# A change to a kernel

A Trainium2 kernel in raw Bass. Each change is traced through the code before it is run; then its result is given, and at the end why.

## The inputs

From the reference program:

~~~python
kernel_name = 'mk_adj_resnorm_d2_adj_r2_d7da6c'
~~~

The reference program's inputs, by name, type and shape:

~~~text
x: float32 [128, 64, 384]
adj: float32 [128, 64, 64]
L0_gnn_wq: float32 [384, 384]
L0_gnn_bq: float32 [384]
L0_gnn_wk: float32 [384, 384]
L0_gnn_bk: float32 [384]
L0_gnn_wv: float32 [384, 384]
L0_gnn_bv: float32 [384]
L0_gnn_wo: float32 [384, 384]
L0_gnn_bo: float32 [384]
L0_gnn_w1: float32 [384, 1536]
L0_gnn_b1: float32 [1536]
L0_gnn_w2: float32 [1536, 384]
L0_gnn_b2: float32 [384]
L0_gnn_alpha1: float32 [384]
L0_gnn_gamma1: float32 [384]
L0_gnn_alpha2: float32 [384]
L0_gnn_gamma2: float32 [384]
L1_gnn_Wq: float32 [384, 384]
L1_gnn_Wk: float32 [384, 384]
L1_gnn_Wv: float32 [384, 384]
L1_gnn_bv: float32 [384]
L1_gnn_Wo: float32 [384, 384]
L1_gnn_bo: float32 [384]
~~~

## The kernel

This version passes the check below. Parts that the changes do not touch are left out, as marked.

~~~python
from contextlib import ExitStack
import concourse.bass as bass
from concourse import mybir
F32 = mybir.dt.float32
F32R = mybir.dt.float32r
ALU = mybir.AluOpType
ACT = mybir.ActivationFunctionType
AX_X = mybir.AxisListType.X
P = 128
GRAPHS, NODES, D = 128, 64, 384
TOKENS = GRAPHS * NODES
TILES = 2
GROUP = TILES * P
GB = GROUP // NODES
NG = TOKENS // GROUP
# ... lines 16 to 41 left out
def layer0(nc, block, sem, x, xT, adj, w, next_w, x2, x2T, next_x, scratch, shared):
    VW = DH0 + 1
    VE = H0 // 2 * VW
    S = H0 * NODES
    ROWS, WHOLE, PART = 4, 32, DH0 - 32
    with ExitStack() as ctx:
        def sb(name, shape, dt=F32):
            return ctx.enter_context(nc.sbuf_tensor(name, shape, dt))
        A = [ctx.enter_context(nc.psum_tensor(f"a_bank{i}", [P, 512], F32)) for i in range(3)]
        PV_BANK = (ctx.enter_context(nc.psum_tensor("a_bank3", [P, 512], F32)), A[2])
# ... lines 52 to 57 stand in the diff
        attn_W = shared["W"]
        for n in ("wq", "wk", "wv", "wo"):
            W[n] = attn_W[n]
        rows = {n: sb(f"a_{n}", [P, D]) for n in ("bo", "alpha1", "gamma1", "b2", "alpha2", "gamma2")}
        bv = sb("a_bv", [P, D])
        mask = sb("a_mask", [P, 2])
        bq, bk, b1 = sb("a_bq", [P, KT]), sb("a_bk", [P, KT]), sb("a_b1", [P, FC])
        bq_raw, bk_raw, one_row = sb("a_bq_raw", [P, KT]), sb("a_bk_raw", [P, KT]), sb("a_one", [P, 1])
        half, eps_rms, eps_ln = (shared[n] for n in ("half", "eps_rms", "eps_ln"))
        sizes = [("x_bo", TILES * D), ("x_res", TILES * D),
                 ("q", KT * GROUP), ("k", 4 * GROUP), ("unused", GB * VE), ("v_nat", TILES * 2 * VE),
# ... lines 69 to 74 left out
        xt_raw, turned_raw = shared["xt_raw"][:], v["ctx"]
        spare = shared["qk"][:].rearrange("p m n -> p (m n)")
# ... lines 77 to 88 left out
        xt = shared["xt"]
        ctx_t = [sb(f"a_ctxt_{s}", [P, KT, GROUP], F32R) for s in ("hi", "lo")]
        x1_t = [sb(f"a_x1t_{s}", [P, KT, GROUP], F32R) for s in ("hi", "lo")]
# ... lines 92 to 114 left out
        w_lo, bias_set, xt_lo, k_done, x1t_lo, v_done, hid_lo, biased, maxed, shifted, rden_done, ctx_done = (
            sem(n) for n in ("w_lo", "bias_set", "xt_lo", "k_done", "x1t_lo", "v_done", "hid_lo", "biased", "maxed",
                             "shifted", "rden_done", "ctx_done"))
        ctxt_lo, y1_done, x1_scaled, x1_done, y2_done, z_scaled, z_done, mean_done, x2_done, res_done = (
            sem(n) for n in ("ctxt_lo", "y1_done", "x1_scaled", "x1_done", "y2_done", "z_scaled", "z_done",
# ... lines 120 to 170 left out
        last = {}
# ... lines 172 to 176 left out
        def _(sp):
# ... lines 178 to 183 left out
            def load_x(g):
                if isinstance(g, int) and g == 1:
                    sp.wait_ge(x1_stored, 16 * N_TURNED)
                wait(sp, y1_done, TILES * g)
# ... lines 188 to 204 left out
            def store_blocks(src, dst, t, stored):
                for s in range(P // 32):
                    sp.dma_start(dst[P // 32 * t + s], src[32 * s:32 * s + 32, t, :].rearrange("p (m c) -> p m c", m=4)).then_inc(
                        stored, 16)
# ... lines 209 to 217 left out
            def load_x1t(g):
                sp.wait_ge(x1_stored, 16 * N_TURNED * (g + 1))
                sp.dma_start(x1t_raw(g), scratch["x1t"]).then_inc(x1t_loaded, 16)
# ... lines 221 to 233 left out
            def load_late():
                for name in ("alpha2", "gamma2"):
                    load_row(rows[name], name, late_loaded)
                for name in ("bo", "bv"):
                    load_row(shared[name], name + "1", late_loaded)
# ... lines 239 to 260 left out
            def load_next_x(n):
# ... lines 262 to 264 left out
                else:
                    sp.wait_ge(shared["next_xt_lo"], n)
                    sp.wait_ge(x2t_stored, 16 * N_TURNED * (NG - 3))
                sp.dma_start(xt_raw, next_x[n]).then_inc(shared["next_xt_loaded"], 16)
            def step(g, new=True, nxt=True, back=True, ffn=True):
                b, f, e = g - 1, g - 2, g - 3
                if nxt:
                    load_xt(g + 1)
                if new:
                    for t in range(TILES):
                        swap_v(g, t)
                if back:
                    for t in range(TILES):
                        store_ctx(b, t)
                if nxt:
                    load_adj(g + 1)
                if back:
                    load_ctxt(b)
                if new:
                    for t in range(TILES):
                        store_p(g, t)
                    load_pt(g)
                if new and not nxt:
                    load_next(0)
                    load_next_x(0)
                    load_next(1)
                if new:
                    load_x(g)
                if back and not new:
                    load_next(2)
                    load_next(3)
# ... lines 296 to 308 stand in the diff
                    load_res(f)
            def begin():
                load_xt(0)
                for i in range(WK + 1):
                    load_piece(sp, pieces[i], w_loaded[i], by_block=False)
                for dst, name in ((bq_raw, "bq"), (bk_raw, "bk"), (shared["ident"], "ident")):
# ... lines 315 to 350 left out
                load_x1t(0)
# ... lines 352 to 366 left out
                load_x1t(1)
# ... lines 368 to 371 left out
            with sp.Fori(4, NG - 1) as g:
                step(g)
            step(NG - 1, nxt=False)
            step(NG, new=False, nxt=False)
            step(NG + 1, new=False, nxt=False, back=False)
# ... lines 377 to 379 left out
            last["sync"] = store_last
        @block.tensor
        def _(pe):
            def mm3(out, lhs, rhs, first, last):
                for n, (a, b) in enumerate(((0, 0), (1, 0), (0, 1))):
                    r = pe.matmul(out, lhs[a], rhs[b], start=first and n == 0, stop=last and n == 2)
                return r
            QK = ((("wk", 1), ("wk", 2)), (("wk", 0), ("wq", 0)), (("wq", 1), ("wq", 2)))
            def qk(g, parts=range(3)):
                pe.wait_ge(xt_lo, g + 1)
                for u in parts:
                    if isinstance(g, int) and g == 0:
                        pe.wait_ge(w_lo, WK + 1 if u == 0 else WQ + 1)
                    elif isinstance(g, int) and g < 4:
                        pe.wait_ge(*((k_done, g) if u == 0 else (q_done, 2 * (g - 1) + u)))
                        if u == 2:
                            wait(pe, ctx_done, TILES * (g - 1))
                    else:
                        pe.wait_ge(silu_done, FP * (g - 3) + 4 + u)
                    for s, (n, m) in enumerate(QK[u]):
                        for k in range(KT):
                            r = mm3(A[u][:, s * GROUP:(s + 1) * GROUP],
# ... lines 402 to 404 left out
            def values(g, t):
# ... lines 406 to 409 left out
                else:
                    pe.wait_ge(y1_done, TILES * (g - 2) + t + 1)
                for k in range(KT):
                    r = mm3(V_BANK[t][:, 0:D], [xt[j][:, k, t * P:(t + 1) * P] for j in range(2)],
# ... lines 414 to 430 left out
            def scores(g):
                pe.wait_ge(q_done, 2 * (g + 1))
                pe.wait_ge(k_done, g + 1)
                pe.wait_ge(v_done, TILES * (g + 1))
                if not isinstance(g, int) or g > 2:
                    pe.wait_ge(y2_done, TILES * (g - 2))
                if isinstance(g, int) and 1 < g < 4:
                    pe.wait_ge(y1_done, TILES * (g - 1))
                for t in range(TILES):
                    for m in (2, 0, 1):
                        for i in range(ROWS):
                            row = slice(WHOLE * i, WHOLE * i + WHOLE)
                            for s in range(2):
                                nodes = slice((TILES * t + s) * NODES, (TILES * t + s + 1) * NODES)
                                at, n = (P * t, 2) if m == 2 else (P * t + NODES * m, 1)
                                r = pe.matmul(s_banks[64 * s:64 * s + 64, i, at:at + n * NODES].rearrange("p (e n) -> p e n", e=n),
                                              q[row, m, nodes], k_t[row, m:m + n, nodes],
                                              start=m == 2, stop=m < 2, skip_group_check=True)
                r.then_inc(s_mm, 1)
            def attn_out(g, t, new):
                if isinstance(g, int) and g == 0:
                    pe.wait_ge(w_lo, WO + 1)
                if t == 0:
# ... lines 454 to 456 left out
                    pe.wait_ge(*((biased, TILES * (g + 2)) if new else (y1_done, TILES * g)))
                for k in range(KT):
                    r = mm3(OUT_BANK[t][:, 0:D], [ctx_t[j][:, k, t * P:(t + 1) * P] for j in range(2)],
                            [W["wo"][j][:, k, :] for j in range(2)], k == 0, k == KT - 1)
                r.then_inc(o_mm, 1)
            def ffn1(f, p, new, back):
# ... lines 463 to 466 left out
                if isinstance(f, int) and f == NG - 2 and p < 3:
                    pe.wait_ge(shared["q_done"], p + 1)
# ... lines 469 to 473 left out
                if p == 2 and back:
                    pe.wait_ge(ctx_done, TILES * (f + 2))
                for s in range(2):
                    m = 2 * p + s
                    for k in range(KT):
                        r = mm3(A[p % 3][:, s * GROUP:(s + 1) * GROUP],
# ... lines 480 to 482 left out
            def ffn2(f, p, new=False):
# ... lines 484 to 491 left out
                for s in range(2):
                    for t in range(TILES):
                        c = s * GROUP + t * P
                        r = mm3(ACC[t][:, 0:D], [hid[j][:, p % RING, c:c + P] for j in range(2)],
# ... lines 496 to 498 left out
            def fill(name, count):
                for _ in range(count):
                    pe.matmul(PV_BANK[0][:, 0:GROUP], W[name][0][:, 0, 0:P], W[name][0][:, 0, 0:GROUP], start=True, stop=True,
                              skip_group_check=True)
            def next_qk():
                pe.wait_ge(shared["next_xt_lo"], 1)
                pe.wait_ge(next_lo, 2)
# ... lines 506 to 516 stand in the diff
            def feed_forward(f, new, back):
                for p in range(3):
                    ffn1(f, p, new, back)
                ffn2(f, 0, new)
                early = back and (not new or isinstance(f, int) and f == 0)
                if early:
                    for t in range(TILES):
# ... lines 524 to 534 left out
            def qkv(g, waits=False):
                qk(g)
# ... lines 537 to 540 left out
            def step(g, new=True, nxt=True, back=True):
                if back:
                    if isinstance(g, int) and (g == 3 or not new):
                        wait_for_pv(g - 1, new)
                    for t in range(TILES):
                        pv(g - 1, t)
                if new:
                    scores(g)
                if back and not new:
                    next_qk()
                feed_forward(g - 2, new, back)
                if nxt:
                    qkv(g + 1, True)
            def bias_rows():
                pe.wait_ge(bias_loaded, 16 * N_BIAS)
                for j, raw in enumerate((bq_raw, bk_raw)):
                    r = pe.matmul(PV_BANK[0][0:KT, j * P:(j + 1) * P], raw[:], shared["ident"][:], start=True, stop=True,
# ... lines 558 to 568 left out
            def begin():
                bias_rows()
                qk(0)
# ... lines 572 to 574 left out
                scores(0)
                qkv(1)
                scores(1)
                qk(2, (0,))
# ... lines 579 to 581 left out
                qk(2, (1, 2))
# ... lines 583 to 590 left out
                scores(2)
                qkv(3)
                pe.wait_ge(ctx_done, TILES * 2)
# ... lines 594 to 597 left out
            with pe.Fori(4, NG - 1) as g:
                step(g)
            step(NG - 1, nxt=False)
            step(NG, new=False, nxt=False)
            step(NG + 1, new=False, nxt=False, back=False)
        @block.scalar
        def _(act):
            def high(piece, loaded, count, done):
                act.wait_ge(loaded, count)
                if piece[1] is w["wq"] or piece[1] is w["wk"]:
                    for m in range(KT):
                        r = act.activation(by_head(halves(piece, 0), m, False), by_head(stage(piece), m, True), ACT.Copy)
                    r.then_inc(done, 1)
                else:
                    act.activation(halves(piece, 0), stage(piece), ACT.Copy).then_inc(done, 1)
            def w1_high(i):
                act.wait_ge(w1_loaded[i], 64)
                act.activation(W["w1"][0][:, :, 512 * i:512 * i + 512], w1_slots[i], ACT.Copy).then_inc(w1_hi, 1)
            def w2_high(which):
                for i in which:
                    act.wait_ge(w2_loaded[i // 2], 32)
                    act.activation(W["w2"][0][:, i, :], w2_slots[i], ACT.Copy).then_inc(w2_hi, 1)
            def split_x(g):
                act.wait_ge(xt_loaded, 16 * (g + 1))
                wait(act, v_mm, TILES * g)
                act.activation(xt[0][:].rearrange("p k n -> p (k n)"), xt_raw, ACT.Copy).then_inc(xt_hi, 1)
            def take_q(g, u):
                wait(act, s_mm, g)
                act.wait_ge(qk_mm, 3 * g + u + 1)
                if u == 1:
                    act.activation(k_t[:, 0, :], A[1][:, 0:GROUP], ACT.Identity, bias=bk[:, 0:1])
                    act.activation(q[:, 0, :], A[1][:, GROUP:2 * GROUP], ACT.Identity, bias=bq[:, 0:1],
                                   scale=SCALE0).then_inc(q_done, 1)
                else:
                    for m in range(2):
                        r = act.activation(q[:, m + 1, :], A[2][:, m * GROUP:(m + 1) * GROUP], ACT.Identity,
                                           bias=bq[:, m + 1:m + 2], scale=SCALE0)
                    r.then_inc(q_done, 1)
            def keep_v(g, t):
# ... lines 637 to 639 left out
                act.activation(v_rows[0:64, a, :], v_nat[0:64, t, 0:VE], ACT.Copy)
                act.activation(v_rows[64:P, b, :], v_nat[64:P, t, VE:2 * VE], ACT.Copy).then_inc(v_kept, 1)
# ... lines 642 to 649 left out
            def take_pt(g, t):
                act.wait_ge(pt_loaded, 16 * (g + 1))
                for s in range(2):
                    half_t = slice(256 * s, 256 * s + 256)
                    r = act.activation(pt[:, t, half_t].rearrange("p (h q j) -> p h q j", q=2, j=32),
                                       prob[:, t, half_t].rearrange("p (q h j) -> p h q j", q=2, j=32), ACT.Copy)
                r.then_inc(pt_done, 1)
            def ctxt_high(g):
                act.wait_ge(ctxt_loaded, 16 * (g + 1))
                wait(act, o_mm, TILES * g)
                act.activation(ctx_t[0][:].rearrange("p k (n j) -> p k n j", j=32),
                               turned_raw.rearrange("p (n k j) -> p k n j", k=KT, j=32), ACT.Copy).then_inc(ctxt_hi, 1)
            def x1t_high(g):
                act.wait_ge(x1t_loaded, 16 * (g + 1))
                wait(act, f1_mm, FP * g)
                act.activation(x1_t[0][:].rearrange("p k (n j) -> p k n j", j=32),
                               x1t_raw(g).rearrange("p (n k j) -> p k n j", k=KT, j=32), ACT.Copy).then_inc(x1t_hi, 1)
            def hidden(f, p):
# ... lines 668 to 674 left out
                for s in range(2):
                    m = 2 * p + s
                    r = act.activation(silu[:, p % 2, s * GROUP:(s + 1) * GROUP], A[p % 3][:, s * GROUP:(s + 1) * GROUP],
# ... lines 678 to 681 left out
                act.activation(hid[0][:, p % RING, :], silu[:, p % 2, :], ACT.Copy).then_inc(hid_hi, 1)
# ... lines 683 to 685 left out
            def mean_square(f):
                for t in range(TILES):
                    square(z, y2_done, ssq2, sq2_done, TILES * f + t + 1, t, silu[:, t, 0:D])
            def variance(e):
                for t in range(TILES):
                    square(z, mean_done, ssq3, sq3_done, 2 * (e + 1), t, v["q"][:, t * D:(t + 1) * D], bias=nmean_c[:, t:t + 1])
            def next_x():
                act.wait_ge(shared["next_xt_loaded"], 16)
                act.wait_ge(v_mm, TILES * NG)
                act.activation(xt[0][:].rearrange("p k (n j) -> p k n j", j=32),
# ... lines 696 to 707 stand in the diff
                hidden(f, 2)
                variance(e)
                for t in range(TILES):
                    square(x1, y1_done, ssq1, sq1_done, TILES * b + t + 1, t, ctxt[:, t, :])
                for p in range(3, 5):
                    hidden(f, p)
# ... lines 714 to 718 left out
                mean_square(f)
            def step(g, new=True, nxt=True, back=True, ffn=True):
                b, f, e = g - 1, g - 2, g - 3
                if new:
                    for t in range(TILES):
                        keep_v(g, t)
                if ffn:
                    hidden(f, 0)
                if new:
                    for t in range(TILES):
                        exp(g, t)
                if ffn:
                    hidden(f, 1)
                if nxt:
                    split_x(g + 1)
                if back:
                    ctxt_high(b)
                if ffn:
                    hidden(f, 2)
                    hidden(f, 3)
                variance(e)
                if ffn and not back:
                    hidden(f, 4)
                if back:
                    for t in range(TILES):
                        square(x1, y1_done, ssq1, sq1_done, TILES * b + t + 1, t, ctxt[:, t, :])
                    hidden(f, 4)
                if new and not nxt:
                    high(next_pieces[0], next_loaded[0], 64, next_hi)
                if ffn:
                    hidden(f, 5)
                if new and not nxt:
                    next_x()
                    high(next_pieces[1], next_loaded[1], 64, next_hi)
                if new:
                    for t in range(TILES):
                        take_pt(g, t)
                if back:
                    x1t_high(b)
# ... lines 758 to 764 stand in the diff
                for i in range(WV + 1):
                    high(pieces[i], w_loaded[i], 16, w_hi)
                act.wait_ge(bias_set, 1)
                for u in (1, 2):
                    take_q(0, u)
                split_x(1)
# ... lines 771 to 793 left out
                for t in range(TILES):
                    square(x1, y1_done, ssq1, sq1_done, t + 1, t, ctxt[:, t, :])
# ... lines 796 to 810 left out
                for t in range(TILES):
                    square(x1, y1_done, ssq1, sq1_done, TILES + t + 1, t, ctxt[:, t, :])
# ... lines 813 to 817 left out
                mean_square(0)
            begin()
            step(3)
            with act.Fori(4, NG - 1) as g:
                step(g)
            step(NG - 1, nxt=False)
            step_last()
            step(NG + 1, new=False, nxt=False, back=False)
            last["scalar"] = (lambda: mean_square(NG - 1), lambda: variance(NG - 1))
        @block.vector
        def _(dve):
# ... lines 829 to 851 left out
            def take_k(g):
                dve.wait_ge(qk_mm, 3 * g + 1)
                wait(dve, s_mm, g)
                dve.tensor_scalar(k_t[:, 1, :], A[0][:, 0:GROUP], bk[:, 1:2], None, ALU.add)
                for e in range(2):
                    r = dve.tensor_scalar(k_t[:, 2 + e, :], A[0][:, GROUP:2 * GROUP], bk[:, 2:3], mask[:, e:e + 1],
# ... lines 858 to 896 left out
            def take_ctx(g, r):
# ... lines 898 to 904 left out
                dve.tensor_tensor(v["ctx"].rearrange("p (h r c) -> p r h c", r=2, c=DH0)[:, r], o[:, :, 0:DH0],
                                  rden[:, r, :].unsqueeze(2).broadcast_to([P, H0, DH0]), ALU.mult).then_inc(ctx_done, 1)
            def turn_ctx(g, t):
                dve.wait_ge(ctx_done, 2 * (g + 1))
# ... lines 909 to 913 left out
            def take_y1(g, t):
# ... lines 915 to 918 left out
                dve.tensor_tensor(x1[:, t, :], OUT_BANK[t][:, 0:D], x_bo[:, t, :], ALU.add).then_inc(y1_done, 1)
# ... lines 920 to 932 left out
            def take_y2(f, t):
                dve.wait_ge(f2_mm, FP * (f + 1))
                dve.wait_ge(x1b2_done, TILES * f + t + 1)
                if t == 0:
                    wait(dve, x2_stored, 16 * f)
                dve.tensor_tensor(z[:, t, :], ACC[t][:, 0:D], x1_b2[:, t, :], ALU.add).then_inc(y2_done, 1)
            def rms_norm(e):
                dve.wait_ge(rstd2_done, e + 1)
                for t in range(TILES):
                    dve.scalar_tensor_tensor(out=z[:, t, :], in0=z[:, t, :], scalar=rstd2[:, t:t + 1],
                                             in1=rows["alpha2"][:], op0=ALU.mult, op1=ALU.mult).then_inc(z_scaled, 1)
                dve.wait_ge(xres_done, e + 1)
                for t in range(TILES):
                    dve.wait_ge(z_scaled, TILES * e + t + 1)
                    dve.scalar_tensor_tensor(out=z[:, t, :], in0=z[:, t, :], scalar=1.0, in1=x_res[:, t, :], op0=ALU.mult,
                                             op1=ALU.add, accum_out=zsum[:, t:t + 1]).then_inc(z_done, 1)
# ... lines 949 to 959 stand in the diff
                for t in range(TILES):
                    dve.wait_ge(x2_done, TILES * e + t + 1)
                    dve.transpose(z_blocks[:, t, :], z[:, t, :]).then_inc(z_turned, 1)
            def add_bo(e):
                for t in range(TILES):
                    dve.wait_ge(z_turned, TILES * e + t + 1)
                    dve.tensor_tensor(z[:, t, :], z[:, t, :], shared["bo"][:], ALU.add).then_inc(res_done, 1)
            def spread_bias():
                dve.wait_ge(bias_row, 1)
                dve.tensor_tensor(spread.rearrange("p b (k c) -> p b k c", k=KT),
                                  PV_BANK[0][0:KT, 0:2 * P].rearrange("p (b c) -> p b c", b=2).unsqueeze(2).broadcast_to([KT, 2, KT, P]),
                                  shared["ident"][0:KT, 0:KT].unsqueeze(1).unsqueeze(3).broadcast_to([KT, 2, KT, P]),
# ... lines 972 to 982 left out
            def next_x():
                dve.wait_ge(shared["next_xt_hi"], 1)
                dve.tensor_tensor(xt[1][:].rearrange("p k (n j) -> p k n j", j=32),
                                  xt_raw.rearrange("p (n k j) -> p k n j", k=KT, j=32),
                                  xt[0][:].bitcast(F32).rearrange("p k (n j) -> p k n j", j=32),
                                  ALU.subtract).then_inc(shared["next_xt_lo"], 1)
            def step_last():
                b, f, e = NG - 1, NG - 2, NG - 3
# ... lines 991 to 996 stand in the diff
                turned_low(ctx_t, turned_raw, ctxt_hi, ctxt_lo, b + 1)
                rms_norm(e)
                hidden_low(f, 2)
                for t in range(TILES):
                    take_y1(b, t)
                scale_x1(b)
# ... lines 1003 to 1009 stand in the diff
                hidden_low(f, 5)
                low(next_pieces[3], next_hi, 4, next_lo)
                turned_low(x1_t, x1t_raw(b), x1t_hi, x1t_lo, b + 1)
                for t in range(TILES):
                    take_y2(f, t)
            def step(g, new=True, nxt=True, back=True, ffn=True):
# ... lines 1016 to 1026 left out
                if ffn:
# ... lines 1028 to 1031 left out
                if ffn:
                    hidden_low(f, 1)
                if nxt:
# ... lines 1035 to 1037 left out
                rms_norm(e)
                if ffn:
                    hidden_low(f, 2)
                    hidden_low(f, 3)
                if back:
                    for t in range(TILES):
                        take_y1(b, t)
                if ffn:
                    hidden_low(f, 4)
                if back:
                    scale_x1(b)
# ... lines 1049 to 1055 stand in the diff
                if isinstance(g, int) and g == 3:
                    dve.wait_ge(late_loaded, 16 * N_LATE)
                if new and not nxt:
                    low(next_pieces[0], next_hi, 1, next_lo)
# ... lines 1060 to 1070 stand in the diff
                    turned_low(x1_t, x1t_raw(b), x1t_hi, x1t_lo, b + 1)
                if nxt:
                    for t in range(TILES):
                        take_v(g + 1, t)
            def begin():
                dve.memset(one_row[:], 1.0).then_inc(one_set, 1)
                split_x(0)
# ... lines 1078 to 1082 left out
                dve.tensor_reduce(mask[:], shared["ident"][:].rearrange("p (i e c) -> p e i c", e=2, c=PART),
# ... lines 1084 to 1163 left out
                for t in range(TILES):
                    take_y2(0, t)
                turned_low(x1_t, x1t_raw(1), x1t_hi, x1t_lo, 2)
            begin()
            step(3)
            with dve.Fori(4, NG - 1) as g:
                step(g)
# ... lines 1171 to 1177 stand in the diff
            pool.memset(eps_rms[:], EPS_RMS).then_inc(half_set, 1)
            pool.memset(eps_ln[:], EPS_LN).then_inc(half_set, 1)
            pool.wait_ge(half_set, 3)
            def add_row(tensor, row, t):
                return pool.tensor_tensor(tensor[:, t, :], tensor[:, t, :], rows[row][:], ALU.add)
            def bias_x(g):
# ... lines 1184 to 1207 left out
            def step(g, new=True, nxt=True, back=True, ffn=True):
                b, f, e = g - 1, g - 2, g - 3
                if isinstance(g, int) and g == 3:
                    pool.wait_ge(late_loaded, 16 * N_LATE)
                bias_res(e)
                if back:
                    bias_x(b)
                root3(e)
                if back:
                    root(b, ssq1, sq1_done, ms1, ms1_done, eps_rms, rstd1, rstd1_done)
                if ffn and (new or back):
                    root2(f)
                if back:
                    add_b2(b)
# ... lines 1222 to 1232 left out
            with pool.Fori(4, NG - 1) as g:
                step(g)
            step(NG - 1, nxt=False)
            step(NG, new=False, nxt=False)
            step(NG + 1, new=False, nxt=False, back=False)
# ... lines 1238 to 1240 left out
            last["gpsimd"] = (finish_pool, lambda: root3(NG - 1))
    return last, {"f1_mm": (f1_mm, FP * NG), "silu_done": (silu_done, FP * NG), "y2_done": (y2_done, TILES * NG),
                  "next_lo": (next_lo, len(next_pieces)), "x2_stored": x2_stored,
                  "x2t_stored": x2t_stored}
def layer1(nc, block, sem, x2, x2T, adj, out, shared, last, free):
    VE = H1 // 2 * DH1
    S = H1 * NODES
    ROWS = P // DH1
    with ExitStack() as ctx:
        def sb(name, shape, dt=F32):
            return ctx.enter_context(nc.sbuf_tensor(name, shape, dt))
        one = [ctx.enter_context(nc.psum_tensor(f"b_bank{i}", [P, 512], F32)) for i in range(4)]
        four = ctx.enter_context(nc.psum_tensor("b_banks", [P, 4, 512], F32))
# ... lines 1254 to 1257 left out
        W = {n: shared["W"][n.lower()] for n in ("Wq", "Wk", "Wv", "Wo")}
        ident = shared["ident"]
        half, eps_ln, bv = shared["half"], shared["eps_ln"], shared["bv"]
        res, y, normed = (sb(f"b_{n}", [P, TILES, D]) for n in ("res", "y", "normed"))
        xt_raw, xt = shared["xt_raw"][:], shared["xt"]
# ... lines 1263 to 1266 left out
        qk_t = shared["qk"]
        score, prob, pt = (sb(f"b_{n}", [P, TILES, S]) for n in ("score", "p", "pt"))
        unused = sb("b_unused", [P, TILES, D])
        ctx_t = [sb(f"b_ctxt_{s}", [P, KT, GROUP], F32R) for s in ("hi", "lo")]
# ... lines 1271 to 1273 left out
        xt_loaded, xt_hi, xt_lo = (shared[n] for n in ("next_xt_loaded", "next_xt_hi", "next_xt_lo"))
# ... lines 1275 to 1278 left out
        qk_mm, q_done = shared["qk_mm"], shared["q_done"]
# ... lines 1280 to 1286 left out
        def _(sp):
# ... lines 1288 to 1307 left out
            def step(g, front=True, back=True, late=True, more=True):
                if front and more and back:
                    load_xt(g + 1)
                if back:
                    load_res(g - 1)
                if front:
                    sp.wait_ge(v_kept, TILES * (g + 1))
                    for t in range(TILES):
                        swap_v(g, t)
                if front and more:
                    load_adj(g + 1)
                if late:
                    store(g - 2)
# ... lines 1321 to 1330 stand in the diff
            step(NG + 1, front=False, back=False)
            sp.wait_ge(out_stored, 16 * NG)
        @block.tensor
        def _(pe):
            def mm3(out, lhs, rhs, first, last):
                for n, (a, b) in enumerate(((0, 0), (1, 0), (0, 1))):
                    r = pe.matmul(out, lhs[a], rhs[b], start=first and n == 0, stop=last and n == 2)
                return r
            def fill(bank, count):
                for _ in range(count):
                    pe.matmul(one[bank][:, 0:GROUP], W["Wq"][0][:, 0, 0:P], W["Wq"][0][:, 0, 0:GROUP], start=True, stop=True,
                              skip_group_check=True)
            def qk(g, u):
# ... lines 1344 to 1350 left out
                for s in range(2):
                    m = 2 * u + s
                    n, m = ("Wq", m) if m < KT else ("Wk", m - KT)
                    for k in range(KT):
                        r = mm3(one[QK_BANK[u]][:, s * GROUP:(s + 1) * GROUP],
# ... lines 1356 to 1358 left out
            def values(g, t):
                pe.wait_ge(q_done, 3 * g + t + 1)
                for k in range(KT):
                    r = mm3(one[V_BANK[t]][:, 0:D], [xt[j][:, k, t * P:(t + 1) * P] for j in range(2)],
                            [W["Wv"][j][:, k, :] for j in range(2)], k == 0, k == KT - 1)
                r.then_inc(v_mm, 1)
            def scores(g, back):
                pe.wait_ge(q_done, 3 * (g + 1))
                if not back:
                    pe.wait_ge(*free["y2_done"])
                for t in range(TILES):
                    for k in range(KT):
                        for i in range(ROWS):
                            row = slice(32 * i, 32 * i + 32)
                            for s in range(2):
                                nodes = slice((TILES * t + s) * NODES, (TILES * t + s + 1) * NODES)
                                at = (KT * t + k) * NODES
                                r = pe.matmul(four[64 * s:64 * s + 64, i, at:at + NODES], qk_t[row, k, nodes],
                                              qk_t[row, KT + k, nodes], start=True, stop=True, skip_group_check=True)
                r.then_inc(s_mm, 1)
# ... lines 1379 to 1390 left out
            def pv(g, t):
                for s in range(2):
                    n = TILES * t + s
                    for h in range(H1 // 2):
                        for r in range(2):
                            k, i = divmod(r * (H1 // 2) + h, ROWS)
                            at = (k - r) * GROUP + n * NODES
# ... lines 1398 to 1402 left out
            def attn_out(g, t, front):
# ... lines 1404 to 1407 left out
                for k in range(KT):
                    r = mm3(two[t][:, 0:D], [ctx_t[j][:, k, t * P:(t + 1) * P] for j in range(2)],
# ... lines 1410 to 1413 left out
            def step(g, front=True, back=True, more=True):
                b = g - 1
                if front:
                    values(g, 0)
                if front and not more:
                    pe.wait_ge(y_done, TILES * b)
                    scores(g, back)
                    values(g, 1)
                    pe.wait_ge(biased, TILES * (g + 1))
                first = isinstance(g, int) and g == 1
                if back:
                    turn_p(b, 0)
                if first:
                    values(g, 1)
                if back:
# ... lines 1429 to 1437 stand in the diff
                        pv(b, t)
                if front and more:
                    for u in range(3):
                        qk(g + 1, u)
                if not more or not front:
                    pe.wait_ge(v_done, TILES * NG - 1)
                    fill(V_BANK[0], FILL_OUT[g - NG + 1])
                if back:
                    for t in range(TILES):
                        attn_out(b, t, front)
            step(0, back=False)
            step(1)
            with pe.Fori(2, NG - 1) as g:
                step(g)
            step(NG - 1, more=False)
            step(NG, front=False)
        @block.scalar
        def _(act):
            def xt_high(g):
                act.wait_ge(xt_loaded, 16 * (g + 1))
                wait(act, v_mm, TILES * g)
                act.activation(xt[0][:].rearrange("p k (n j) -> p k n j", j=32),
                               xt_raw.rearrange("p (n k j) -> p k n j", k=KT, j=32), ACT.Copy).then_inc(xt_hi, 1)
            def take_q(g, u):
                wait(act, s_mm, g)
                act.wait_ge(qk_mm, 3 * g + u + 1)
                act.activation(qk_t[:, 2 * u:2 * u + 2, :].rearrange("p k n -> p (k n)"), one[QK_BANK[u]][:], ACT.Copy,
                               scale=QK_SCALE).then_inc(q_done, 1)
            def keep_v(g, t):
# ... lines 1467 to 1469 left out
                act.activation(v_rows[0:64, a, :], v_nat[0:64, t, 0:VE], ACT.Copy)
                act.activation(v_rows[64:P, b, :], v_nat[64:P, t, VE:2 * VE], ACT.Copy).then_inc(v_kept, 1)
# ... lines 1472 to 1474 left out
            def take_pt(g, t):
                act.wait_ge(pt_mm, TILES * g + t + 1)
                wait(act, pv_mm, TILES * (g - 1) + t + 1)
                act.activation(pt[:, t, :], two[t][:, 0:S], ACT.Copy).then_inc(pt_done, 1)
            def ctxt_high(g, r):
                act.wait_ge(pv_mm, TILES * (g + 1))
                wait(act, o_mm, TILES * g)
                for low, high, k in CTX_ROWS[r]:
                    at = (k - r) * GROUP
                    i = act.activation(ctx_t[0][low:high, k, :], one[PV_BANK[r]][low:high, at:at + GROUP], ACT.Copy)
# ... lines 1485 to 1495 left out
            last["scalar"][0]()
            def step(g, front=True, back=True, late=True, more=True):
                b = g - 1
                if front and not more:
                    for t in range(TILES):
                        square(g - 2, t)
                    norm(g - 2)
                    for t in range(TILES):
                        take_pt(b, t)
                    for t in range(TILES):
                        exp(g, t)
                        ctxt_high(b, t)
                    for t in range(TILES):
                        keep_v(g, t)
                    return
                if back:
                    for t in range(TILES):
                        take_pt(b, t)
                if front and more:
                    xt_high(g + 1)
                if front and back and not late:
                    last["scalar"][1]()
                if front and late:
                    for t in range(TILES):
                        square(g - 2, t)
                if back:
                    for r in range(2):
                        ctxt_high(b, r)
                if late and not front:
                    for t in range(TILES):
                        square(g - 2, t)
                if front:
                    for t in range(TILES):
                        keep_v(g, t)
                if late:
                    norm(g - 2)
                if front and more:
                    take_q(g + 1, 0)
                if front:
                    exp(g, 0)
                if front and more:
                    take_q(g + 1, 1)
                if front:
                    exp(g, 1)
                if front and more:
                    take_q(g + 1, 2)
            step(0, back=False, late=False)
            step(1, late=False)
            with act.Fori(2, NG - 1) as g:
                step(g)
            step(NG - 1, more=False)
# ... lines 1547 to 1549 left out
        def _(dve):
# ... lines 1551 to 1591 left out
            def ctxt_low(g, r):
                dve.wait_ge(ctxt_hi, 2 * g + r + 1)
                for low, high, k in CTX_ROWS[r]:
                    at = (k - r) * GROUP
                    i = dve.tensor_tensor(ctx_t[1][low:high, k, :], one[PV_BANK[r]][low:high, at:at + GROUP],
# ... lines 1597 to 1608 left out
            def step(g, front=True, back=True, late=True, more=True):
                b = g - 1
                if front and not more:
                    take_v(g, 0)
                    for t in range(TILES):
                        add_adj(g, t)
                    for t in range(TILES):
                        find_max(g, t)
                    find_magnitude(g, 0)
                    take_v(g, 1)
                    invert_sum(g, 0)
                    for r in range(2):
                        ctxt_low(b, r)
                    find_magnitude(g, 1)
                    invert_sum(g, 1)
                    finish(b)
                    return
                if front:
                    for t in range(TILES):
                        take_v(g, t)
                if front and more:
                    xt_low(g + 1)
                if front:
                    for t in range(TILES):
                        add_adj(g, t)
                if back:
                    ctxt_low(b, 0)
                if front:
                    for t in range(TILES):
                        find_max(g, t)
                if back:
                    ctxt_low(b, 1)
                if front:
                    for t in range(TILES):
                        find_magnitude(g, t)
                        invert_sum(g, t)
                if front and not late:
                    last["vector"][g]()
                if back:
# ... lines 1648 to 1653 stand in the diff
                step(g)
            step(NG - 1, more=False)
            step(NG, front=False)
            step(NG + 1, front=False, back=False)
        @block.gpsimd
        def _(pool):
# ... lines 1660 to 1676 left out
            def step(g, front=True, back=True, late=True, more=True):
                if front and not late:
                    last["gpsimd"][g]()
                if late:
                    root(g - 2)
                if front:
                    for t in range(TILES):
                        shift(g, t)
                    for t in range(TILES):
                        scale_p(g, t)
            step(0, back=False, late=False)
            step(1, late=False)
            with pool.Fori(2, NG - 1) as g:
                step(g)
            step(NG - 1, more=False)
            step(NG, front=False)
            step(NG + 1, front=False, back=False)
def program(nc, a, out):
    x2 = nc.dram_tensor("x2", (TOKENS, D), F32).ap()
# ... lines 1696 to 1703 left out
    xT = a["xT"].rearrange("(k p) (g n) -> g p k n", p=P, n=GROUP)
# ... lines 1705 to 1711 left out
    with ExitStack() as ctx:
        def sb(name, shape, dt=F32):
            return ctx.enter_context(nc.sbuf_tensor(name, shape, dt))
        def sem(name):
            return ctx.enter_context(nc.semaphore(name))
        shared = {"W": {n: [sb(f"{n}_{s}", [P, KT, D], F32R) for s in ("hi", "lo")]
# ... lines 1718 to 1720 left out
        shared |= {n: sb(n, [P, TILES]) for n in ("half", "eps_rms", "eps_ln")}
        shared |= {"xt": [sb(f"xt_{s}", [P, KT, GROUP], F32R) for s in ("hi", "lo")], "xt_raw": sb("xt_raw", [P, KT * GROUP])}
        shared |= {"qk": sb("qk", [P, 2 * KT, GROUP])}
        shared |= {n: sem(n) for n in ("next_xt_loaded", "next_xt_hi", "next_xt_lo")}
        shared |= {"qk_mm": sem("b_qk_mm"), "q_done": sem("b_q_done")}
        block = ctx.enter_context(nc.Block())
        last, free = layer0(nc, block, sem, groups(a["x"]), xT, groups(a["adj"]), w0, w1, groups(x2),
                            x2T.rearrange("g (m i) (s c) -> g s i m c", i=32, c=D // 4), x2T[0:2], scratch, shared)
        layer1(nc, block, sem, groups(x2), x2T, groups(a["adj"]), groups(out), shared, last, free)
# ... lines 1730 to 1761 left out
~~~

## The check

Each version is built for the chip and then run in the instruction-level simulator with its race detector on. The run must end, and the outputs must be finite and agree with the reference within bounds. A version can fail by a data race, a semaphore race, a deadlock, NaN or inf, wrong values, a read of memory that it has not written, or a refusal by the build. The simulator fills memory that was never written with NaN and refuses most reads of bytes that still belong to an earlier tile. The race detector takes semaphore waits and drains, with what follows from them, as order. Queue order serves between TensorE's matmuls and transposes, except in the row-tile case below; on another engine it does not order a compute instruction's write after an earlier compute instruction's read, whatever the distance. It also counts as data races, when nothing orders them, two engines on one PSUM bank and 32-partition quadrant, reads included; two matmuls from different row tiles of one tiling mode into one bank and quadrant; and two Pool instructions in which different Q7 cores both read or both write the same 16 partitions, the cores being counted from each operand's start partition. A wait on an engine's compute instruction covers its earlier compute instructions. Most reads of SBUF or PSUM bytes last written under another tensor's name are refused, padding included.

## Change 1, to the kernel above

~~~diff
--- before.py
+++ after.py
@@ -52,6 +52,7 @@
         s_banks = ctx.enter_context(nc.psum_tensor("a_banks", [P, ROWS, 512], F32))
         V_BANK = OUT_BANK = (s_banks[:, 0, :], s_banks[:, 1, :])
         ACC = (s_banks[:, 2, :], s_banks[:, 3, :])
+        NEXT_BANK = (A[0], A[1], OUT_BANK[0])
         wide = {"wq": D, "wk": D, "wv": D, "wo": D, "w1": F, "w2": D}
         tall = {n: FC if n == "w2" else KT for n in wide}
         W = {n: [sb(f"a_{n}_{s}", [P, tall[n], wide[n]], F32R) for s in ("hi", "lo")] for n in ("w1", "w2")}
@@ -296,13 +297,14 @@
                 if back:
                     for t in range(TILES):
                         store_x1(b, t)
+                if back and not nxt:
+                    load_x1t(b)
                 if back and not new:
-                    load_x1t(b)
                     load_next_x(1)
                 if not back:
                     load_res(f)
                 store_x2(e)
-                if back and new:
+                if nxt:
                     load_x1t(b)
                 store_x2t(e)
                 if back:
@@ -506,11 +508,11 @@
                 pe.wait_ge(silu_done, FP * (NG - 2))
                 for u in range(3):
                     if u == 2:
-                        pe.wait_ge(ctx_done, TILES * NG)
+                        pe.wait_ge(y1_done, TILES * (NG - 1))
                     for s in range(2):
                         n, m = divmod(2 * u + s, KT)
                         for k in range(KT):
-                            r = mm3(A[u][:, s * GROUP:(s + 1) * GROUP],
+                            r = mm3(NEXT_BANK[u][:, s * GROUP:(s + 1) * GROUP],
                                     [W[("wq", "wk")[n]][j][:, k, m * P:(m + 1) * P] for j in range(2)],
                                     [xt[j][:, k, :] for j in range(2)], k == 0, k == KT - 1)
                     r.then_inc(shared["qk_mm"], 1)
@@ -696,12 +698,13 @@
                                xt_raw.rearrange("p (n k j) -> p k n j", k=KT, j=32), ACT.Copy).then_inc(shared["next_xt_hi"], 1)
             def take_next_q(u):
                 act.wait_ge(shared["qk_mm"], u + 1)
-                act.activation(shared["qk"][:, 2 * u:2 * u + 2, :].rearrange("p m n -> p (m n)"), A[u][:], ACT.Copy,
+                act.activation(shared["qk"][:, 2 * u:2 * u + 2, :].rearrange("p m n -> p (m n)"), NEXT_BANK[u][:], ACT.Copy,
                                scale=QK_SCALE).then_inc(shared["q_done"], 1)
             def step_last():
                 b, f, e = NG - 1, NG - 2, NG - 3
                 for u in range(3):
                     take_next_q(u)
+                mean_square(f - 1)
                 for p in range(2):
                     hidden(f, p)
                 ctxt_high(b)
@@ -758,7 +761,7 @@
                 if nxt:
                     for u in (1, 2):
                         take_q(g + 1, u)
-                if ffn and (new or back):
+                if nxt:
                     mean_square(f)
             def begin():
                 split_x(0)
@@ -949,11 +952,12 @@
                 dve.wait_ge(z_done, TILES * (e + 1))
                 dve.tensor_scalar(nmean[:], zsum[:], -1.0 / D, None, ALU.mult).then_inc(mean_done, 1)
                 dve.tensor_scalar(nmean_c[:], zsum[:], -ROOT / D, None, ALU.mult).then_inc(mean_done, 1)
-            def layer_norm(e, stored):
+            def layer_norm(e):
                 dve.wait_ge(rstd3_done, e + 1)
                 for t in range(TILES):
                     dve.tensor_scalar(z[:, t, :], z[:, t, :], nmean[:, t:t + 1], rstd3[:, t:t + 1],
                                       ALU.add, ALU.mult).then_inc(x2_done, 1)
+            def turn_x2(e, stored):
                 dve.wait_ge(pt_done, TILES * stored)
                 if not isinstance(e, int) or e > 0:
                     dve.wait_ge(x2t_stored, 16 * N_TURNED * e)
@@ -991,6 +995,8 @@
                 for t in range(TILES):
                     take_ctx(b, t)
                 for t in range(TILES):
+                    take_y2(f - 1, t)
+                for t in range(TILES):
                     turn_ctx(b, t)
                 for p in range(2):
                     hidden_low(f, p)
@@ -1003,7 +1009,8 @@
                 for t in range(TILES):
                     turn_x1(b, t)
                 hidden_low(f, 3)
-                layer_norm(e, NG)
+                layer_norm(e)
+                turn_x2(e, NG)
                 add_bo(e)
                 hidden_low(f, 4)
                 low(next_pieces[2], next_hi, 3, next_lo)
@@ -1049,7 +1056,8 @@
                     for t in range(TILES):
                         turn_x1(b, t)
                 if not new and not back:
-                    layer_norm(e, NG)
+                    layer_norm(e)
+                    turn_x2(e, NG)
                     add_bo(e)
                 if ffn:
                     hidden_low(f, 5)
@@ -1060,11 +1068,12 @@
                     next_x()
                     low(next_pieces[1], next_hi, 2, next_lo)
                 if new or back:
-                    layer_norm(e, g + 1 if new else NG)
+                    layer_norm(e)
+                    turn_x2(e, g + 1 if new else NG)
                     add_bo(e)
                 if nxt:
                     take_k(g + 1)
-                if ffn:
+                if nxt or not back:
                     for t in range(TILES):
                         take_y2(f, t)
                 if back:
@@ -1171,7 +1180,8 @@
             step(NG - 1, nxt=False)
             step_last()
             step(NG + 1, new=False, nxt=False, back=False)
-            last["vector"] = (lambda: rms_norm(NG - 1), lambda: layer_norm(NG - 1, NG), lambda: add_bo(NG - 1))
+            last["vector"] = (lambda: rms_norm(NG - 1), lambda: layer_norm(NG - 1), lambda: turn_x2(NG - 1, NG),
+                              lambda: add_bo(NG - 1))
         @block.gpsimd
         def _(pool):
             pool.memset(half[:], -0.5).then_inc(half_set, 1)
@@ -1321,10 +1331,11 @@
             step(0, back=False, late=False)
             step(1, late=False)
             step(2)
+            step(3)
             last["sync"]()
             sp.wait_ge(free["x2_stored"], 16 * NG)
             sp.wait_ge(free["x2t_stored"], 16 * N_TURNED * NG)
-            with sp.Fori(3, NG - 1) as g:
+            with sp.Fori(4, NG - 1) as g:
                 step(g)
             step(NG - 1, more=False)
             step(NG, front=False)
@@ -1429,9 +1440,11 @@
                     turn_p(b, 1)
                 if front and more and not first:
                     values(g, 1)
+                if first:
+                    scores(g, back)
                 if back:
                     wait_for_pv(b)
-                if front and more:
+                if front and more and not first:
                     scores(g, back)
                 if back:
                     for t in range(TILES):
@@ -1648,6 +1661,7 @@
                     finish(b)
                 if front and back and not late:
                     last["vector"][2]()
+                    last["vector"][3]()
             step(0, back=False, late=False)
             step(1, late=False)
             with dve.Fori(2, NG - 1) as g:
~~~

### Trace

**Step 1. Hunks in order.**
- 52: `NEXT_BANK = (A[0], A[1], OUT_BANK[0])`, a new name for existing PSUM.
- 296: SP issues `load_x1t(b)` before `store_x2(e)` at g = NG-1 too.
- 506: `next_qk` u = 2 writes `s_banks[:, 0, :]` and waits on `y1_done` instead of `ctx_done`.
- 696: `take_next_q` reads `NEXT_BANK[u]`; `step_last` gains `mean_square(f - 1)`.
- 758: ACT `mean_square(f)` runs only if `nxt`.
- 949, 1003, 1049, 1060: `layer_norm` is split into `layer_norm` and `turn_x2`.
- 991, 1068: DVE `take_y2(NG-3)` moves from step NG-1 into `step_last`.
- 1171, 1648: `last["vector"]` has four entries; `[2]` and `[3]` run after `finish(0)`.
- 1321: layer 1 SP runs `step(3)` before `last["sync"]()`.
- 1429: layer 1 PE, g = 1: `scores(1)` moves ahead of `wait_for_pv(0)`.

**Step 2. NEXT_BANK[2], earlier users.** NG = 8192/256 = 32. Is `s_banks[:, 0, :]` free when u = 2 starts? Its last users are `scores(31)` and then `attn_out(30, 0)`, both in PE step 31. `take_y1(30)` reads the latter, and `y1_done` is then 2·31 = 62. The new wait `y1_done, TILES * (NG - 1)` is 62. `attn_out(30)` with `new` waits on `biased` at 64 before writing, which puts the readers of `scores(31)` ahead of it. That is free.

**Step 3. NEXT_BANK[2], later user.** `attn_out(31, 0)` writes the same bank. Must it follow `take_next_q(2)`? `ffn1` for f = NG-2 has `pe.wait_ge(shared["q_done"], p + 1)` for p = 0, 1, 2, so PE has seen 3. `feed_forward` issues the early `attn_out` only after three `ffn1` calls. A[2] is still held by `pv(31)`, but `ffn1` p = 2 waits on `ctx_done` at 2·(30+2) = 64, so removing the old `ctx_done` wait leaves A[2] guarded. What `take_next_q(2)` overwrites in `shared["qk"]` through `spare` depends on left-out aliases; no conclusion is drawn there.

**Step 4. Moved take_y2 and mean_square.** Counts: loop trips end at g = 30 with f = 28. Step 31 now skips f = 29, `step_last` does f - 1 = 29 and at its end f = 30, and step 33 does f = 31 on DVE, whose mean square stands in `last["scalar"]`. Each f occurs once, in order.

Does Pool block? In step 31 `root2(29)` now waits for ACT `step_last`, after `take_next_q`. Those need `next_qk`, hence `next_xt_lo` 1 and `next_lo` 2 (DVE step 31), `y1_done` 62, and `pv(31)`. None of these printed requirements needs Pool's `add_b2(30)`, which sits behind `root2(29)`. `take_y2(29)` needs `x1b2_done` up to 60, from `add_b2(29)` in Pool step 30, and `x2_stored` 16·29, the stores of e ≤ 28, issued by SP in step 31. Then `ffn2` and `rms_norm(29)` proceed. No cycle appears in the printed lines.

**Step 5. load_x1t order.** At g = 31 it waits on `x1_stored` for b = 30, whose stores precede it in the same step. At g = 32 it is issued as before, and at g = 33 neither branch is taken. Trips with `nxt` keep the later place. The loads stay one per b.

**Step 6. Split norm and last["vector"].** Layer 1 DVE calls `last["vector"][0]` at g = 0, `[1]` at g = 1, then `[2]` and `[3]` after `finish(0)`. So `turn_x2(31)` precedes `add_bo(31)`, and each still waits on `x2_done` or `z_turned`. `turn_x2` waits on `x2t_stored` for 31 groups, stores that SP issued in layer 0. The four indices match the four lambdas.

**Step 7. SP step(3) before the last store.** It reads x2T[4] and x2[2]. Are these written? `load_next_x` waited on `x2t_stored, 16 * N_TURNED * (NG - 3)`, which covers x2T[0..28]. For x2, `take_y2(f)` waits on `x2_stored` 16·f, and SP's later stores follow `res_done` behind it, so x2[2] is long ordered. No printed layer 1 wait on another engine needs `last["sync"]`. The buffer holding the last z was already held past `store(0)`, with the single-buffered layer 1 tensors already written by then; one more trip adds no new writer in the printed code.

**Step 8. Layer 1 scores(1), banks.** Which banks does it write? `four[64 * s:64 * s + 64, i, at:at + NODES]` covers i = 0..3 with `at` up to 5·64, so columns 0..383 of all four banks on all partitions.

Where does `turn_p` put its result? ACT shows it: `act.activation(pt[:, t, :], two[t][:, 0:S], ACT.Copy)` after `pt_mm`. ROWS·KT = 12 heads, which fill S = 12·64 = 768 fp32, or 3072 bytes. One PSUM bank holds 512 fp32, as the Trainium skill's PSUM page says, so `two[t]` spans two banks. Layer 1 allocates four one-bank tensors plus `four`, all eight banks. A 768-column slice cannot come from a 512-column `one[i]`, so `two[0]` and `two[1]` are views of `four`. The line defining `two` is left out, but these sizes leave no other home. The last-step order agrees: it waits on `biased` between `scores` and `turn_p`, as shared banks require.

**Step 9. Layer 1 PE at g = 1, by hand.** Issue order is now `values(1, 0)`, `turn_p(0, 0)`, `values(1, 1)`, `turn_p(0, 1)`, `scores(1, True)`, `wait_for_pv(0)`, `pv(0, t)`.

What keeps `scores(1)` behind `take_pt(0, 0)` and `take_pt(0, 1)`? `scores` is printed whole: it waits on `q_done, 3 * (g + 1)`, which is 6, and skips the `y2_done` wait because `back` is true. ACT raised `q_done` to 6 with `take_q(1, 0..2)` in its step 0. `take_pt(0, *)` opens ACT step 1, after those increments, so a count of 6 covers neither copy.

Could `turn_p(0, 1)` carry the wait? Its lines are left out, but any wait inside it precedes or accompanies its own `pt_mm` increment to 2, while `take_pt(0, 1)` needs `pt_mm` 2 before it may start. A PE wait for that copy placed before the transposes would stall forever. So at least `take_pt(0, 1)` reading `two[1]` is unordered with `scores(1)`.

Before the change `wait_for_pv(0)` came first, and `pv(0)` needs `pt`, so `pt_done` had to stand by there. That order is gone only at g = 1; trips 2 to 30 keep `wait_for_pv` before `scores`.

**Step 10. Effect.** PE moves from the transposes to `scores(1)` without a stop and writes the banks ACT is to read. This is a TensorE write against a ScalarE read of the same bytes, bank and quadrants. The skill's PSUM page says the hardware does not arbitrate this pair. Values of group 0 not yet copied to `pt` may also be overwritten, but the missing order is met on every schedule.

**Step 11. Weighing.** The layer 0 bank move closes on `y1_done` 62 and `q_done` 3, and the moved SP and DVE work closes on its printed counts. The hoisted `scores(1)` has no semaphore path from `take_pt(0, 1)`. Wrong values could follow, but the race detector should report the PSUM conflict first. The forecast is a data race in layer 1 at g = 1.

Verdict before the run: it fails with a data race (chance of passing: 4 in 100).

### Result

The version failed with a data race.

~~~text
PsumBankConflict: PSUM bank conflict (core 0): PE WRITE(b_banks) and the earlier Activation READ(b_banks) both use PSUM bank 4, partitions 0-31, and nothing orders them: the earlier instruction is Activation instruction #1422 and engine PE is only synchronized with Activation instructions through #1421.
Prior Instruction I-5771 : ACT Activation wait:S[b_pt_mm]>=1 out=[dt.float32@b_pt_set:[[1536, 128], [1, 768]]] in=[dt.float32@b_banks_set:[[2048, 128], [1, 768]], 0, 1, 0] func=ActivationFunctionType.Copy  update:S[b_pt_done]++1
Current Instruction I-5017 :  PE Matmult wait:S[b_q_done]>=6 out=[dt.float32@b_banks_set:[[2048, 64], [1, 64]]] in=[dt.float32@qk_set+768:[[1536, 32], [1, 64]], dt.float32@qk_set:[[1536, 32], [1, 64]]] start_tensor_calc=True stop_tensor_calc=True tile_size=(32, 64) tile_position=(0, 0) 
~~~

## Trying a fix

Step 9 found it. The `scores(1)` matmul waiting on `b_q_done` 6 writes PSUM bank 4 of `b_banks`, which `take_pt(0, 0)`, Activation #1422, reads; PE is synchronized only through #1421. The hoist needs `pt_done` 2, covering both copies, while still preceding `wait_for_pv(0)`.

~~~diff
--- before.py
+++ after.py
@@ -1442,4 +1442,5 @@
                     values(g, 1)
                 if first:
+                    pe.wait_ge(pt_done, TILES * g)
                     scores(g, back)
                 if back:
~~~

Each `take_pt` adds one to `pt_done`, so `TILES * g` at g = 1 is 2 and covers both copies of group 0. They need only transposes already issued, so no cycle arises, and group 1 cannot raise the count before its own scores. What `wait_for_pv(0)` also awaited may have ordered a reader that now races, and later parts of the change, such as SP `step(3)`, are not yet proved by a run. Chance of passing: 84 in 100.

The patched version passed the check.

The pass confirms that `pt_done` at 2 orders `scores(1)` after both copies, and that nothing else in the change fails the check; the patched version was not run on a chip. The patch cures the fault. It gives up the overlap of `scores(1)` with those copies and keeps the hoist ahead of `wait_for_pv(0)`. What that helper waits for stands in left-out lines; if it were `pt_done` alone, the added wait would leave nothing of the hoist. No hunk was tested alone, and the printed code shows no second place to mend.

## Why change 1 failed

The deciding rule is the check's: two engines on one PSUM bank and quadrant need an order, and a count that ACT raised before a read does not cover that read. Before the change `wait_for_pv(0)`, whose lines are left out, very likely gave that order, since `pv(0)` needs `pt`.

The PSUM page agrees that the hardware neither arbitrates nor stalls. A chip would likely give wrong results too (not run): colliding accesses raise an error and the read mostly returns wrong data, and `scores(1)` may overwrite probabilities not yet copied.

The trace in hindsight. The forecast of a data race was right. Steps 8 and 9 decided it, and both hold. Step 9 argued "at least" for `take_pt(0, 1)`; the message names the first copy, `take_pt(0, 0)`, which step 9 had also put beyond the count.

Step 8 inferred the left-out definition of `two` from sizes, and the `b_banks` read settles it for `two[0]`. Step 9 inferred the left-out waits of `turn_p` and `wait_for_pv`. Step 7 on the last z buffer and step 3 on the `spare` aliases rested on left-out lines; the pass of the patched version, which keeps those changes, settles both for this check.

To carry over. When a matmul group is hoisted over a helper that waits, list every earlier access by another engine to the PSUM banks and quadrants it writes, and check that its remaining waits, directly or through another engine, put it after each of them; a semaphore raised earlier on the accessing engine does not cover them.
